# A change to a kernel

A Trainium2 kernel in raw Bass. Each change is traced through the code before it is run; then its result is given, and at the end why.

## The inputs

From the reference program:

~~~python
kernel_name = 'mk_macaron_d2_jaxref_r8_925d19'
~~~

The reference program's inputs, by name, type and shape:

~~~text
L0_attn_X: float32 [2, 1024, 128]
L0_attn_W_KQV: float32 [384, 128]
L0_attn_W_O: float32 [128, 128]
L0_ffn_weight_q: int8 [128, 128]
L0_ffn_weight_scale: float32 [128]
L0_ffn_bias: float32 [128]
L1_attn_w_q: float32 [16, 64, 128]
L1_attn_w_k: float32 [16, 64, 128]
L1_attn_w_v: float32 [16, 64, 128]
L1_attn_w_o: float32 [1024, 128]
L1_ffn_w_gate: int32 [384, 128]
L1_ffn_w_up: int32 [384, 128]
L1_ffn_w_down: int32 [128, 384]
~~~

## The kernel

This version passes the check below. Parts that the changes do not touch are left out, as marked.

~~~python
from contextlib import ExitStack
import concourse.bass as bass
from concourse import mybir
ALU = mybir.AluOpType
ACT = mybir.ActivationFunctionType
# ... lines 6 to 11 stand in the diff
B = 2
S = 1024
T = S // P
H = 16
D0 = P // H
D1 = 64
HID = 384
HC = HID // P
SLOTS = 8
# ... lines 21 to 26 stand in the diff
Q_EPS = 1e-6
MAGIC = 1.5 * 2.0**23
SCALE0 = float(D0) ** -0.5
SCALE1 = float(D1) ** -0.5
W_SCALE = 1.0 / 127.0
RING = 3
# ... lines 33 to 35 left out
def plan_units():
    units = []
# ... lines 38 to 46 left out
            units.append((("mm", s, b), "V"))
    int_ffn(0)
    for b in range(B):
        units.append((("turn", 1, b), "A"))
        for half in range(2):
            units.append((("qkv", b, half), "AV"))
# ... lines 53 to 58 stand in the diff
        units.append((("turn", 4, b), "A"))
    for b in range(B):
        units.append((("mm", 4, b), "V"))
    gated_ffn(5)
    return units
UNITS = plan_units()
UNIT_AT = {key: n for n, (key, _) in enumerate(UNITS)}
def filled(key):
    return UNIT_AT[key] + 1
def read_by(engine, n):
    return sum(engine in who for _, who in UNITS[: n + 1])
def grouped(widths):
    steps = []
# ... lines 72 to 77 left out
def group_steps(exps, maxes, turn_next, turn_after):
    steps = []
# ... lines 80 to 84 left out
    if turn_next:
        steps.append(("shifted_q", 1, None, "V"))
    if exps:
        steps.append(("heads", 0, None, "V"))
    if turn_after:
# ... lines 90 to 107 stand in the diff
        self.steps, self.times = steps, times
        self.before = after
        self.n0 = after.n0 + after.times * len(after.steps) if after else 0
        self.c0 = {e: (after.c0[e] + after.times * after.reads(e)) if after else 0 for e in "AV"}
        assert self.n0 % RING == 0 and (times == 1 or len(steps) % RING == 0)
    def reads(self, e, upto=None):
        return sum(s[-1] == e for s in self.steps[:upto])
    def filled(self, k, i):
        return self.n0 + k + 1 + i * len(self.steps)
    def read(self, e, k, i):
        return self.c0[e] + self.reads(e, k + 1) + i * self.reads(e)
    def bank(self, k):
        return 2 * ((self.n0 + k) % RING)
    def freed(self, k, i):
        if k >= RING:
            e = self.steps[k - RING][-1]
            return e, self.read(e, k - RING, i)
        back = RING - k
        last = self.before or self
        if self.before is None:
            return None
        if self.times > 1:
            assert [s[-1] for s in self.steps[-RING:]] == [s[-1] for s in last.steps[-RING:]]
        e = last.steps[-back][-1]
        later = sum(s[-1] == e for s in last.steps[len(last.steps) - back + 1 :])
        return e, self.c0[e] - later + i * self.reads(e)
GROUP_FIRST = Turn(
    [("k", 0, None, "A"), ("q", 0, None, "V")]
    + [("max", 0, m, "V") for m in MAX_STEPS]
    + [("shifted_q", 0, None, "V"), ("k", 1, None, "A"), ("q", 1, None, "V")]
)
GROUP_LOOP = Turn(2 * group_steps(True, True, True, True), (G - 2) // 2, GROUP_FIRST)
# ... lines 140 to 152 stand in the diff
PAIR_TURNS = pair_turns()
def macaron_block_kernel(nc, x, w_kqv, w_o0, w_int, w_scale, bias, w_q, w_k, w_v, w_o1, w_gate, w_up,
                         w_down, ident, mask_q, mask_k, head_mask, rope_cos, rope_sin, out):
    ctx = ExitStack()
    with ctx:
        def sb(name, shape, dt=F32):
            return ctx.enter_context(nc.sbuf_tensor(name, shape, dt))
        def sem(name):
            return ctx.enter_context(nc.semaphore(name))
        X = sb("X", [P, B, T, P])
# ... lines 163 to 169 left out
        big = sb("big", [P, 16384])
# ... lines 171 to 173 left out
        VS = sb("VS", [P, 2, T, GH, 32])
        OT = sb("OT", [P, S])
        acts = sb("acts", [P, G, T, GH * D0])
        stats = sb("stats", [P, 16, B, T])
        mx0 = sb("mx0", [P, T, GH])
# ... lines 179 to 185 stand in the diff
        wsc_s = sb("wsc_s", [P, P])
        bias_s = sb("bias_s", [P, P])
        wqkv1 = sb("wqkv1", [P, 3, H * D1])
        wo1_s = sb("wo1_s", [P, NP, P])
        wg_s = sb("wg_s", [P, 2, HID])
# ... lines 191 to 196 stand in the diff
        bigb = big[:, :].bitcast(BF16)
        Qs = bigb[:, 0:16384].rearrange("p (n t s c) -> p n t s c", n=B * NP, t=T, s=SLOTS)
        Ks = bigb[:, 16384:32768].rearrange("p (n t s c) -> p n t s c", n=B * NP, t=T, s=SLOTS)
        KT = work[:, :, :, :, :].rearrange("p w b t c -> p (w b t c)").bitcast(BF16).rearrange(
# ... lines 201 to 208 stand in the diff
            "p (r t h c) -> p r t h c", r=2, t=T, h=2)
        Y1 = OT[:, :].rearrange("p (t c) -> p t c", t=T)
        ws1 = sb("ws1", [P, 2, 2, P])
        prf = Pr[:, :, :, :].rearrange("p r h s -> p (r h s)")
        cosT = prf[:, 0:2048].rearrange("p (t c) -> p t c", t=T)
# ... lines 214 to 220 left out
        ps = ctx.enter_context(nc.psum_tensor("ps", [P, 8, 512], F32))
        def banks(b, n):
            return ps[:, b:b + n, :].rearrange("p a c -> p (a c)")
        def ubank(key):
            return 4 * (UNIT_AT[key] % 2)
        x_in, w_in, k_in = sem("x_in"), sem("w_in"), sem("k_in")
        wprep = sem("wprep")
        centred, squared, var_ready, sd_ready = sem("centred"), sem("squared"), sem("var_ready"), sem("sd_ready")
        norm_ready = sem("norm_ready")
        pe_unit, act_unit, dve_unit = sem("pe_unit"), sem("act_unit"), sem("dve_unit")
        split_done, dups_done, slots_set = sem("split_done"), sem("dups_done"), sem("slots_set")
        ring_filled, ring_act, ring_dve = sem("ring_filled"), sem("ring_act"), sem("ring_dve")
        ring_read = {"A": ring_act, "V": ring_dve}
        shift_ready, acts_laid = sem("shift_ready"), sem("acts_laid")
# ... lines 235 to 241 stand in the diff
        block = ctx.enter_context(nc.Block())
        x_v = x.rearrange("(b t p) c -> p b t c", b=B, t=T)
        o_v = out.rearrange("(b t p) c -> p b t c", b=B, t=T)
        @block.sync
        def _(sp):
            for b in range(B):
                sp.dma_start(X[:, b], x_v[:, b]).then_inc(x_in, 16)
# ... lines 249 to 252 left out
            for n, w in enumerate((w_q, w_k, w_v)):
                sp.dma_start(wqkv1[:, n, :], w).then_inc(w_in, 16)
            sp.dma_start(wo1_s[:], w_o1.rearrange("(n p) c -> p n c", p=P)).then_inc(w_in, 16)
            for b in range(B):
                sp.wait_ge(dve_unit, read_by("V", UNIT_AT[("mm", 5, b)]))
                sp.dma_start(o_v[:, b], X[:, b]).then_inc(out_done, 16)
# ... lines 259 to 262 left out
        def _(pool):
# ... lines 264 to 276 left out
            pool.wait_ge(act_unit, read_by("A", UNIT_AT[("qkv", B - 1, 1)]))
            stage_values(0, 0)
            stage_values(1, 1)
            with pool.Fori(1, G // 2) as i:
                for r in range(2):
# ... lines 282 to 311 stand in the diff
            for n, (dst, src) in enumerate(((raw_int, w_int), (wsc_s[:], w_scale), (bias_s[:], bias),
                                            (id_s[:], ident), (raw_masks[:, 0], mask_q),
                                            (raw_masks[:, 1], mask_k), (hm_s[:], head_mask),
                                            (raw_gu[:, 0, :], w_gate), (raw_gu[:, 1, :], w_up),
                                            (raw_d, w_down.rearrange("(n p) c -> p n c", p=P)))):
                act.dma_start(dst, src).then_inc(k_in, 16)
            def unit(key):
                act.wait_ge(pe_unit, filled(key))
# ... lines 320 to 325 left out
            def turned(s, b, dst, bf=False):
# ... lines 327 to 329 left out
                a.activation(dst, src, ACT.Copy).then_inc(act_unit, 1)
# ... lines 331 to 335 left out
            def gated(s):
                norm(s)
                for b in range(B):
                    turned(s, b, XT[:, b])
                    for c in range(HC):
                        key = ("up", s, b, c)
                        unit(key)
                        last = ("up", s, b, c - 2) if c >= 2 else ("up", s, b - 1, c + 1) if b else None
                        if last:
                            act.wait_ge(dve_unit, read_by("V", UNIT_AT[last]))
# ... lines 346 to 351 left out
            for b in range(B):
                turned(1, b, XT[:, b])
                for half in range(2):
# ... lines 355 to 358 left out
                    a.activation(V0[:, b * GB:(b + 1) * GB, t0:t0 + 4, :].rearrange("p g t c -> p t g c"),
                                 src.rearrange("p t (g c) -> p t g c", g=GB), ACT.Copy).then_inc(act_unit, 1)
# ... lines 361 to 368 left out
            def group_turn(turn, i, g0):
                base, par = g0
                done = 0
                for k, (kind, ahead, arg, reader) in enumerate(turn.steps):
# ... lines 373 to 377 left out
                    slot = banks(turn.bank(k), 2)
                    r = (par + done + ahead) % 2
                    if kind == "k":
                        act.wait_ge(ring_filled, turn.filled(k, i))
# ... lines 382 to 384 left out
                        ins.then_inc(ring_act, 1)
                    if kind == "exp":
                        t, j, n = arg
                        w = (T - t) * P
                        if j == 0:
                            act.wait_ge(pv0, T * (base + done) + t + 1)
                        act.wait_ge(ring_filled, turn.filled(k, i))
                        src = slot.rearrange("p (n c) -> p n c", n=n)[:, :, 0:w]
                        a.activation(Pr[:, t % 2, j:j + n, 0:w], src, ACT.Exp, scale=SCALE0).then_inc(ring_act, 1)
                        if t == T - 1:
                            act.wait_ge(pv0, T * (base + done + 1) + FREE)
                            a.activation(OT[:], banks(6, 2), ACT.Copy).then_inc(acc0_saved, 1)
# ... lines 397 to 401 left out
            act.wait_ge(ring_dve, GROUP_LAST.read("V", len(GROUP_LAST.steps) - 1, 0))
            for b in range(B):
                a.activation(D[:, b].rearrange("p t (g c) -> p t g c", g=GB),
                             acts[:, b * GB:(b + 1) * GB].rearrange("p g t c -> p t g c"), ACT.Copy).then_inc(acts_laid, 1)
            for b in range(B):
# ... lines 407 to 412 stand in the diff
            gated(3)
            norm(4)
            for b in range(B):
                turned(4, b, XT[:, b])
# ... lines 417 to 442 stand in the diff
            gated(5)
        @block.vector
        def _(dve):
            v = nc.vector
            steps = [0, None, 0]
            def link(ins):
                ins.then_inc(dve_step, 1)
                steps[0] += 1
# ... lines 451 to 456 stand in the diff
            def centre(s, b):
                link(v.reduce_sum(stats[:, 0, b, :], X[:, b], AX.X))
                link(v.tensor_scalar(stats[:, 1, b, :], stats[:, 0, b, :], 1.0 / P, None, ALU.mult))
                v.tensor_tensor(D[:, b], X[:, b], small(stats[:, 1, b, :]), ALU.subtract).then_inc(centred, 1)
            def variance(s, b):
# ... lines 462 to 485 left out
            def int_ffn(s):
# ... lines 487 to 495 left out
                for b in range(B):
                    key = ("mm", s, b)
                    dve.wait_ge(pe_unit, filled(key))
                    acc = banks(ubank(key), 2).rearrange("p (t c) -> p t c", t=T)
                    for t in range(T):
                        ins = v.scalar_tensor_tensor(W[:, b, t], acc[:, t], stats[:, 7, b, t:t + 1], wsc_s[:],
                                                     ALU.mult, ALU.mult)
                    ins.then_inc(dve_unit, 1)
                    dve.wait_ge(dve_unit, read_by("V", UNIT_AT[key]))
                    link(v.tensor_tensor(W[:, b], W[:, b], bias_s[:].unsqueeze(1).to_broadcast([P, T, P]), ALU.add))
                    link(v.tensor_tensor(X[:, b], X[:, b], W[:, b], ALU.add))
            def add_to_x(key, b, factor):
                dve.wait_ge(pe_unit, filled(key))
                acc = banks(ubank(key), 2).rearrange("p (t c) -> p t c", t=T)
                v.scalar_tensor_tensor(X[:, b], acc, factor, X[:, b], ALU.mult, ALU.add).then_inc(dve_unit, 1)
                dve.wait_ge(dve_unit, read_by("V", UNIT_AT[key]))
            def gated(s):
                norm(s)
                for b in range(B):
                    for c in range(HC):
                        key = ("up", s, b, c)
                        dve.wait_ge(act_unit, read_by("A", UNIT_AT[key]))
                        dve.wait_ge(pe_unit, filled(key))
                        v.tensor_tensor(ffn_h[:, c], ffn_g[:, c % 2 if b == 0 else (c + 1) % 2],
                                        banks(ubank(key) + 2, 2), ALU.mult).then_inc(dve_unit, 1)
# ... lines 521 to 526 stand in the diff
            link(v.tensor_scalar(wsc_s[:], wsc_s[:], 0.5, None, ALU.mult))
            link(v.tensor_scalar(bias_s[:], bias_s[:], 0.5, None, ALU.mult))
            v.tensor_scalar(wg_s[:], raw_gu, W_SCALE, None, ALU.mult).then_inc(wprep, 1)
            link(v.tensor_scalar(wd_s[:], raw_d, W_SCALE, None, ALU.mult))
            int_ffn(0)
            norm(1)
            dve.wait_ge(w_in, 16 * W_LOADS)
            for b in range(B):
                for half in range(2):
                    key = ("qkv", b, half)
                    dve.wait_ge(pe_unit, filled(key))
                    dve.wait_ge(act_unit, read_by("A", UNIT_AT[key]))
# ... lines 539 to 545 left out
                    v.tensor_tensor(r2[:, :, :, 1], pairs[:, :, :, 0], sp[:, :, :, 1], ALU.mult).then_inc(dve_unit, 1)
                    dve.wait_ge(dve_unit, read_by("V", UNIT_AT[key]))
                    link(v.tensor_tensor(R, R, R2, ALU.add))
                    for n, (stack, parts) in enumerate(((Ks, K_PARTS), (Qs, Q_PARTS))):
                        rest = R[:, :, n * P:(n + 1) * P].rearrange("p t (n c) -> p t n c", n=NP)
                        view = stack[:, b * NP:(b + 1) * NP, t0:t0 + 4]
                        for part in range(3):
                            dst = view[:, :, :, parts.index(part), :].rearrange("p n t c -> p t n c")
                            ins = v.tensor_copy(dst, rest)
                            if part < 2:
# ... lines 556 to 561 stand in the diff
                    if reader != "V":
                        continue
                    dve.wait_ge(ring_filled, turn.filled(k, i))
                    slot = banks(turn.bank(k), 2)
                    if kind == "max":
                        t, j, n = arg
                        src = slot.rearrange("p (n c) -> p n c", n=n)[:, :, 0:(t + 1) * P]
                        v.tensor_reduce(mx0[:, t, j:j + n], src, AX.X, ALU.max, negate=True).then_inc(ring_dve, 1)
                        if (t, j + n) == (T - 1, GH):
                            dve.wait_ge(ring_dve, turn.read("V", k, i))
# ... lines 572 to 579 left out
                    if kind in ("q", "shifted_q"):
                        dst = QT if kind == "q" else QmT
                        v.tensor_copy(dst[:], slot.bitcast(BF16).rearrange("p (n s) -> p n s", n=2)).then_inc(ring_dve, 1)
                    if kind == "heads":
                        src = slot.rearrange("p (t h c) -> p t h c", t=T, h=GH)
                        link(v.reciprocal(rs0[:], src[:, :, :, D0]))
                        v.tensor_tensor(acts[:, base + done].rearrange("p t (h d) -> p t h d", h=GH),
                                        src[:, :, :, 0:D0], rs0[:].unsqueeze(3).to_broadcast([P, T, GH, D0]),
                                        ALU.mult).then_inc(ring_dve, 1)
                        done += 1
            def looped(times, links, body):
                start = steps[0]
                with dve.Fori(0, times) as i:
                    steps[1:] = [i, links]
                    body(i)
                assert steps[0] == start + links, (steps[0] - start, links)
                steps[:] = [start + links * times, None, 0]
            group_turn(GROUP_FIRST, 0, 0, 0)
            looped(GROUP_LOOP.times, 10, lambda i: group_turn(GROUP_LOOP, i, 2 * i, 2 * i + 1))
# ... lines 599 to 609 stand in the diff
                    acc = ps[:, 6:8, 0:4 * VW].rearrange("p a (t c) -> p a t c", t=4)
                    rs = rs1[:, h].rearrange("p (a t) -> p a t", a=2)
                    link(v.reciprocal(rs, acc[:, :, :, D1]))
                    v.tensor_tensor(Y1[:, :, h * D1:(h + 1) * D1].rearrange("p (a t) c -> p a t c", a=2),
# ... lines 614 to 648 stand in the diff
        @block.tensor
        def _(pe):
            te = nc.tensor
            def unit(key, ring=None):
                n = UNIT_AT[key]
                if n >= 2:
                    for e, s in (("A", act_unit), ("V", dve_unit)):
                        if e in UNITS[n - 2][1]:
                            pe.wait_ge(s, read_by(e, n - 2))
                if ring:
                    for e in "AV":
                        pe.wait_ge(ring_read[e], ring.read(e, len(ring.steps) - 1, 0))
                return ubank(key)
            def turn_half(key, src, ident_ap, bf=False, ring=None):
                b0 = unit(key, ring)
                for t in range(T):
                    if bf:
                        dst = banks(b0, 1).bitcast(BF16)[:, t * P:(t + 1) * P]
                    else:
                        dst = banks(b0, 2)[:, t * P:(t + 1) * P]
                    ins = te.transpose(dst, src(t), ident_ap)
                ins.then_inc(pe_unit, 1)
            def int_ffn(s):
                for b in range(B):
# ... lines 673 to 675 left out
                    b0 = unit(key)
                    pe.wait_ge(act_unit, read_by("A", UNIT_AT[("turn", s, b)]))
# ... lines 678 to 680 left out
                    ins.then_inc(pe_unit, 1)
            def gated(s):
                for b in range(B):
                    pe.wait_ge(norm_ready, B * s + b + 1)
                    turn_half(("turn", s, b), lambda t: D[:, b, t], id_s[:])
                    for c in range(HC):
                        key = ("up", s, b, c)
                        b0 = unit(key)
                        pe.wait_ge(act_unit, read_by("A", UNIT_AT[("turn", s, b)]))
# ... lines 690 to 693 left out
                        ins.then_inc(pe_unit, 1)
                    key = ("mm", s, b)
                    b0 = unit(key)
                    pe.wait_ge(dve_unit, read_by("V", UNIT_AT[("up", s, b, HC - 1)]))
# ... lines 698 to 701 left out
                    ins.then_inc(pe_unit, 1)
# ... lines 703 to 706 left out
            for b in range(B):
                pe.wait_ge(norm_ready, B * 1 + b + 1)
                turn_half(("turn", 1, b), lambda t: D[:, b, t], id_s[:])
                for half in range(2):
                    key = ("qkv", b, half)
                    b0 = unit(key)
# ... lines 713 to 723 left out
            def scores(slot, off, lhsT, rhs, w, mask, mask_at):
                for c in range(0, w, 512):
                    n = min(512, w - c)
                    diag = c <= mask_at < c + n
                    ins = te.matmul(slot[:, off + c:off + c + n], lhsT, rhs[:, c:c + n], start=True, stop=not diag)
                    if diag:
                        ins = te.matmul(slot[:, off + mask_at:off + mask_at + P], idb_s[:], mask[:],
                                        start=False, stop=True)
                return ins
            def group_turn(turn, i, base, par):
                done = 0
                waiting = None
# ... lines 736 to 751 left out
                for k, (kind, ahead, arg, reader) in enumerate(turn.steps):
                    g = base + done + ahead
                    r = (par + done + ahead) % 2
                    if kind == "exp" and arg[:2] == (0, 0):
                        last = [q for q in range(k) if turn.steps[q][0] == "shifted_q"]
                        if last:
                            pe.wait_ge(ring_dve, turn.read("V", last[-1], i))
                        else:
                            pe.wait_ge(ring_dve, turn.c0["V"] + i * turn.reads("V"))
                    if kind == "max" and arg[:2] == (0, 0):
                        last = [q for q in range(k) if turn.steps[q][0] == "q"]
                        for e in "AV":
                            if last:
                                pe.wait_ge(ring_read[e], turn.read(e, last[-1], i))
                            else:
                                pe.wait_ge(ring_read[e], turn.c0[e] + i * turn.reads(e))
                    if kind == "heads":
                        pe.wait_ge(acc0_saved, base + done + 1)
                    if kind == "shifted_q":
                        pe.wait_ge(shift_ready, g + 1)
                    slot = free_slot(turn, k, i)
# ... lines 773 to 782 left out
                    if kind in ("k", "q", "shifted_q"):
                        te.sem_inc(pe_gate, 1)
                        src = Ks if kind == "k" else Qs
                        dst = slot.bitcast(BF16)
# ... lines 787 to 794 left out
                    ins.then_inc(ring_filled, 1)
                    nxt = turn.steps[k + 1][0] if k + 1 < len(turn.steps) else None
                    if waiting and (kind == "exp" or nxt == "heads"):
                        weigh(*waiting)
                        waiting = None
                    if kind == "exp" and arg[1] + arg[2] == GH:
                        waiting = (arg[0], turn.read("A", k, i))
                        if nxt == "heads":
                            weigh(*waiting)
                            waiting = None
                    if kind == "heads":
                        done += 1
            for n in range(2):
                u = UNIT_AT[("qkv", B - 1, 1)] - n
                pe.wait_ge(act_unit, read_by("A", u))
                pe.wait_ge(dve_unit, read_by("V", u))
# ... lines 811 to 816 left out
            for b in range(B):
                pe.wait_ge(acts_laid, b + 1)
                turn_half(("acts", b), lambda t: D[:, b, t], id_s[:], ring=GROUP_LAST)
                key = ("mm", 1, b)
                b0 = unit(key)
                pe.wait_ge(act_unit, read_by("A", UNIT_AT[("acts", b)]))
                for t in range(T):
# ... lines 824 to 829 stand in the diff
                pe.wait_ge(norm_ready, B * 4 + b + 1)
                turn_half(("turn", 4, b), lambda t: D[:, b, t], id_s[:])
            def pair_turn(turn, i, pair, first_pair, b, par=0):
                done = 0
                waiting = None
                def weigh(h, t, read, r, n):
                    pe.wait_ge(ring_act, read)
# ... lines 837 to 842 left out
                                        skip_group_check=True)
                    ins.then_inc(pv1, 1)
                def read_before(e, k, kinds):
                    last = [q for q in range(k) if turn.steps[q][0] in kinds]
                    if last:
# ... lines 848 to 900 stand in the diff
                        done += 1
            for b, (first, loop, last) in enumerate(PAIR_TURNS):
                if b == 0:
# ... lines 904 to 913 stand in the diff
                key = ("mm", 4, b)
                b0 = unit(key, last)
                for t in range(T):
                    for n in range(NP):
                        ins = te.matmul(banks(b0, 2)[:, t * P:(t + 1) * P], YT[:, n, t * P:(t + 1) * P],
                                        wo1_s[:, n], start=n == 0, stop=n == NP - 1)
                ins.then_inc(pe_unit, 1)
# ... lines 921 to 941 left out
def kernel(L0_attn_X, L0_attn_W_KQV, L0_attn_W_O, L0_ffn_weight_q, L0_ffn_weight_scale, L0_ffn_bias,
# ... lines 943 to 965 left out
    args = [nc.dram_tensor(f"in_{n}_dram", a.shape, mybir.dt.from_np(a.dtype), kind="ExternalInput").ap()
            for n, a in arrays.items()]
    args.append(nc.dram_tensor("out_0_dram", (B * S, P), F32, kind="ExternalOutput").ap())
# ... lines 969 to 971 left out
~~~

## The check

Each version is built for the chip and then run in the instruction-level simulator with its race detector on. The run must end, and the outputs must be finite and agree with the reference within bounds. A version can fail by a data race, a semaphore race, a deadlock, NaN or inf, wrong values, a read of memory that it has not written, or a refusal by the build. The simulator fills memory that was never written with NaN and refuses most reads of bytes that still belong to an earlier tile.

## Change 1, to the kernel above

~~~diff
--- before.py
+++ after.py
@@ -6,6 +6,7 @@
 AX = mybir.AxisListType
 F32 = mybir.dt.float32
 BF16 = mybir.dt.bfloat16
+F16 = mybir.dt.float16
 I32 = mybir.dt.int32
 I64 = mybir.dt.int64
 P = 128
@@ -21,6 +22,8 @@
 GH = 4
 G = B * H // GH
 GB = H // GH
+SHIFT_TOP, SHIFT_LOW = 2.0**14, 2.0**3
+QK_BOUND = 4096.0
 VW = 66
 NP = H // 2
 LN_EPS = 1e-5
@@ -53,6 +56,7 @@
     for b in range(B):
         units.append((("acts", b), "A"))
         units.append((("mm", 1, b), "V"))
+    units.append((("wscale",), "V"))
     int_ffn(2)
     gated_ffn(3)
     for b in range(B):
@@ -90,18 +94,24 @@
         steps.append(("k", 1, None, "A"))
         steps.append(("q", 1, None, "V"))
     return steps
-def pair_steps(project_next):
+def pair_steps(exps, maxes, project):
     steps = []
     for h in range(2):
-        steps += [("max", h, t, "V") for t in range(T)]
-        if h == 1:
-            steps.append(("shift", 0, None, "A"))
-    steps += [("exp", 0, t, "A") for t in range(T)]
-    steps.insert(len(steps) - T + 2, ("shift", 1, None, "A"))
-    if project_next:
-        steps += [("proj_q", 0, None, "A"), ("proj_k", 0, None, "V"), ("proj_v", 0, None, "V")]
-    steps += [("exp", 1, t, "A") for t in range(T)]
-    steps += [("yT", 0, None, "V"), ("yT", 1, None, "V")]
+        for t in range(T):
+            if exps:
+                steps.append(("exp", h, t, "A"))
+            if maxes and (h, t) == (1, 1):
+                steps.append(("shift", 0, None, "A"))
+            if maxes:
+                steps.append(("max", h, t, "V"))
+    if project:
+        steps += [("proj_q", 2, None, "V"), ("proj_k", 2, None, "V")]
+    if maxes:
+        steps.insert(len(steps) if exps else len(steps) - 2, ("shift", 1, None, "A"))
+    if project:
+        steps.append(("proj_v", 2, None, "V"))
+    if exps:
+        steps += [("yT", 0, None, "V"), ("yT", 1, None, "V")]
     return steps
 class Turn:
     def __init__(self, steps, times=1, after=None):
@@ -140,13 +150,13 @@
 GROUP_LAST = Turn(
     group_steps(True, True, True, False) + group_steps(True, False, False, False), 1, GROUP_LOOP
 )
-PROJECT = [("proj_q", 0, None, "A"), ("proj_k", 0, None, "V"), ("proj_v", 0, None, "V")]
+PROJECT = [("proj_q", 1, None, "V"), ("proj_k", 1, None, "V"), ("proj_v", 1, None, "V")]
 def pair_turns():
     turns, after = [], GROUP_LAST
     for _ in range(B):
-        first = Turn(PROJECT, 1, after)
-        loop = Turn(2 * pair_steps(True), (NP - 2) // 2, first)
-        last = Turn(pair_steps(True) + pair_steps(False), 1, loop)
+        first = Turn(PROJECT + pair_steps(False, True, True), 1, after)
+        loop = Turn(2 * pair_steps(True, True, True), (NP - 2) // 2, first)
+        last = Turn(pair_steps(True, True, False) + pair_steps(True, False, False), 1, loop)
         turns.append((first, loop, last))
         after = last
     return turns
@@ -179,7 +189,12 @@
         mr0 = sb("mr0", [P, 2, T, GH])
         rs0 = sb("rs0", [P, T, GH])
         mx1 = sb("mx1", [P, 2, T])
+        sh1 = sb("sh1", [P, 2, T, 2], F16)
         rs1 = sb("rs1", [P, 2, T])
+        wmax = sb("wmax", [P, 2])
+        wsum = sb("wsum", [P, 2])
+        qk_scale = sb("qk_scale", [P, 2])
+        exp_scale = sb("exp_scale", [P, 1])
         wkqv_s = sb("wkqv_s", [P, 3 * P])
         wo0_s = sb("wo0_s", [P, P])
         wint_s = sb("wint_s", [P, P], BF16)
@@ -191,6 +206,8 @@
         wd_s = sb("wd_s", [P, HC, P])
         id_s = sb("id_s", [P, P])
         idb_s = sb("idb_s", [P, P], BF16)
+        idh_s = sb("idh_s", [P, P], F16)
+        ones_s = sb("ones_s", [P, P])
         mq_s = sb("mq_s", [P, P], BF16)
         mk_s = sb("mk_s", [P, P], BF16)
         hm_s = sb("hm_s", [P, 2])
@@ -201,8 +218,9 @@
             "p (r h s) -> p r h s", r=2, h=GH)
         QT = ffn_h[:, 0].bitcast(BF16).rearrange("p (n s) -> p n s", n=2)
         QmT = ffn_h[:, 1].bitcast(BF16).rearrange("p (n s) -> p n s", n=2)
-        Q1 = big[:, 0:4096].rearrange("p (r h s) -> p r h s", r=2, h=2)
-        K1 = big[:, 4096:8192].rearrange("p (r h s) -> p r h s", r=2, h=2)
+        bigh = big[:, :].bitcast(F16)
+        QK = bigh[:, 0:16384].rearrange("p (m r h s) -> p m r h s", m=4, r=2, h=2)
+        Q1, K1, Q2, K2 = (QK[:, m] for m in range(4))
         YT = big[:, 8192:16384].rearrange("p (n s) -> p n s", n=NP)
         Pr1 = Pr[:, 0, 0:2, :]
         VA = Pr[:, 1, :, :].rearrange("p a s -> p (a s)")[:, 0:2 * T * 2 * VW].rearrange(
@@ -235,7 +253,10 @@
         v_staged, vs_set = sem("v_staged"), sem("vs_set")
         pv0, acc0_saved = sem("pv0"), sem("acc0_saved")
         pv1, acc1_saved = sem("pv1"), sem("acc1_saved")
-        rows_set, q_cleared, w_staged = sem("rows_set"), sem("q_cleared"), sem("w_staged")
+        rows_set, w_staged = sem("rows_set"), sem("w_staged")
+        wmax_ready, scale_ready, w_scaled = sem("wmax_ready"), sem("scale_ready"), sem("w_scaled")
+        high_done = sem("high_done")
+        shift1_ready = sem("shift1_ready")
         dve_step = sem("dve_step")
         pe_gate = sem("pe_gate")
         out_done = sem("out_done")
@@ -282,30 +303,35 @@
                     pool.wait_ge(pv0, T * (2 * i + r - 1) + FREE)
                     stage_values(2 * i + r, r)
             pool.wait_ge(ring_filled, GROUP_LAST.filled(len(GROUP_LAST.steps) - 1, 0))
-            g.memset(Q1[D1:P, 0], 0.0).then_inc(q_cleared, 1)
-            g.memset(Q1[D1:P, 1], 0.0).then_inc(q_cleared, 1)
-            g.memset(K1[D1:P], 0.0).then_inc(rows_set, 1)
+            g.memset(Q2[D1:P], 0.0)
+            g.memset(K2[D1:P], 0.0).then_inc(rows_set, 1)
             pool.wait_ge(rows_set, 1)
-            g.memset(K1[D1:D1 + 1], 1.0).then_inc(rows_set, 1)
+            g.memset(K2[D1:D1 + 2], SHIFT_LOW).then_inc(rows_set, 1)
+            pool.wait_ge(rows_set, 2)
+            g.memset(K2[D1:D1 + 1], SHIFT_TOP).then_inc(rows_set, 1)
             pool.wait_ge(pv0, T * G + FREE)
-            pool.wait_ge(rows_set, 2)
+            pool.wait_ge(rows_set, 3)
             g.memset(VA[:, :, :, :, D1:D1 + 1].rearrange("p r t h c -> p (r t h) c"), 1.0).then_inc(rows_set, 1)
             def stage_weights(pair, r):
                 g.tensor_copy(ws1[:, r], wqkv1[:, 0:2, bass.ds(pair * P, P)]).then_inc(w_staged, 1)
             def weights_of(turn, k, i, pair, r):
                 pool.wait_ge(ring_filled, turn.filled(k, i))
                 stage_weights(pair, r)
-            n = len(pair_steps(True))
-            proj_k = [k for k, s in enumerate(pair_steps(True)) if s[0] == "proj_k"][0]
+            pool.wait_ge(w_scaled, 1)
+            proj_k = {turn: [k for k, s in enumerate(turn.steps) if s[0] == "proj_k"]
+                      for turns in PAIR_TURNS for turn in turns}
             for b, (first, loop, last) in enumerate(PAIR_TURNS):
                 if b == 0:
                     stage_weights(0, 0)
-                else:
-                    weights_of(PAIR_TURNS[b - 1][2], proj_k, 0, 0, 0)
-                stage_weights(1, 1)
-                with pool.Fori(0, loop.times) as i:
+                    stage_weights(1, 1)
+                weights_of(first, proj_k[first][0], 0, 2, 0)
+                weights_of(first, proj_k[first][1], 0, 3, 1)
+                with pool.Fori(0, loop.times - 1) as i:
                     for r in range(2):
-                        weights_of(loop, r * n, i, 2 * i + 2 + r, r)
+                        weights_of(loop, proj_k[loop][r], i, 2 * i + 4 + r, r)
+                if b + 1 < B:
+                    for r in range(2):
+                        weights_of(loop, proj_k[loop][r], loop.times - 1, r, r)
         @block.scalar
         def _(act):
             a = nc.scalar
@@ -407,6 +433,9 @@
                 key = ("acts", b)
                 unit(key)
                 a.activation(XT[:, b], banks(ubank(key), 2), ACT.Copy).then_inc(act_unit, 1)
+            act.wait_ge(scale_ready, 1)
+            a.activation(wqkv1[:, 0], wqkv1[:, 0], ACT.Copy, scale=qk_scale[:, 0:1])
+            a.activation(wqkv1[:, 1], wqkv1[:, 1], ACT.Copy, scale=qk_scale[:, 1:2]).then_inc(w_scaled, 1)
             norm(2)
             for b in range(B):
                 turned(2, b, XQT[:, b], True)
@@ -417,26 +446,26 @@
             def pair_turn(turn, i, pair, first_pair, par=0):
                 done = 0
                 for k, (kind, h, t, reader) in enumerate(turn.steps):
-                    here = (par + done) % 2
-                    if reader == "A":
+                    slot = banks(turn.bank(k), 2)
+                    if kind in ("proj_q", "proj_k"):
                         act.wait_ge(ring_filled, turn.filled(k, i))
-                        slot = banks(turn.bank(k), 2)
-                        if kind == "proj_q":
-                            nxt = (here + 1) % 2 if turn.steps is not PROJECT else 0
-                            a.activation(Q1[0:D1, nxt, 0], slot[0:D1], ACT.Copy)
-                            a.activation(Q1[0:D1, nxt, 1], slot[D1:P], ACT.Copy).then_inc(ring_act, 1)
-                        if kind == "shift":
-                            a.activation(Q1[D1:D1 + 1, here, h], slot[0:1], ACT.Copy).then_inc(ring_act, 1)
-                        if kind == "exp":
-                            w = (T - t) * P
-                            act.wait_ge(pv1, T * (2 * (pair + first_pair + done) + h) + t + 1)
-                            a.activation(Pr1[:, t % 2, 0:w], slot[:, 0:w], ACT.Exp, scale=SCALE1).then_inc(ring_act, 1)
+                        dst, r = Q1 if kind == "proj_q" else K1, (par + done + h) % 2
+                        a.activation(dst[0:D1, r, 0], slot[0:D1], ACT.Copy)
+                        a.activation(dst[0:D1, r, 1], slot[D1:P], ACT.Copy).then_inc(high_done, 1)
+                    if kind == "shift":
+                        act.wait_ge(ring_filled, turn.filled(k, i))
+                        a.activation(Q2[D1:D1 + 2, (par + done + 1) % 2, h], slot.bitcast(F16)[D1:D1 + 2, 0:S],
+                                     ACT.Copy).then_inc(ring_act, 1)
+                    if kind == "exp":
+                        w = (T - t) * P
+                        act.wait_ge(pv1, T * (2 * (first_pair + pair + done) + h) + t + 1)
+                        act.wait_ge(ring_filled, turn.filled(k, i))
+                        a.activation(Pr1[:, t % 2, 0:w], slot[:, 0:w], ACT.Exp,
+                                     scale=exp_scale[:, 0:1]).then_inc(ring_act, 1)
                     if kind == "yT" and h == 1:
                         done += 1
             for b, (first, loop, last) in enumerate(PAIR_TURNS):
-                if b == 0:
-                    act.wait_ge(rows_set, 3)
-                pair_turn(first, 0, 0, b * NP, 1)
+                pair_turn(first, 0, -1, b * NP, 1)
                 with act.Fori(0, loop.times) as i:
                     pair_turn(loop, i, 2 * i, b * NP)
                 pair_turn(last, 0, NP - 2, b * NP)
@@ -451,6 +480,7 @@
                 dve.wait_ge(dve_step, steps[0] if steps[1] is None else steps[0] + steps[1] * steps[2])
             def small(ap):
                 return ap.unsqueeze(2).to_broadcast([P, T, P])
+            v.memset(ones_s[:], 1.0)
             v.sem_inc(pv0, FREE)
             v.sem_inc(pv1, FREE)
             dve.wait_ge(x_in, 16 * B)
@@ -521,6 +551,7 @@
                     add_to_x(("mm", s, b), b, 0.5)
             dve.wait_ge(k_in, 16 * 10)
             v.tensor_copy(idb_s[:], id_s[:])
+            v.tensor_copy(idh_s[:], id_s[:])
             v.tensor_copy(mq_s[:], raw_masks[:, 0])
             v.tensor_copy(mk_s[:], raw_masks[:, 1])
             v.tensor_copy(wint_s[:], raw_int.bitcast(I32).rearrange("p (c two) -> p c two", two=2)[:, :, 0]).then_inc(wprep, 1)
@@ -556,6 +587,9 @@
                                 link(ins)
                                 link(v.tensor_tensor(rest, rest, dst, ALU.subtract))
                     ins.then_inc(split_done, 1)
+            v.tensor_reduce(wmax[:, 0:1], wqkv1[:, 0], AX.X, ALU.max, apply_absolute_value=True)
+            v.tensor_reduce(wmax[:, 1:2], wqkv1[:, 1], AX.X, ALU.max,
+                            apply_absolute_value=True).then_inc(wmax_ready, 1)
             def group_turn(turn, i, base, next_group):
                 done = 0
                 for k, (kind, ahead, arg, reader) in enumerate(turn.steps):
@@ -599,11 +633,23 @@
             group_turn(GROUP_LAST, 0, G - 2, G - 1)
             for b in range(B):
                 add_to_x(("mm", 1, b), b, 1.0)
+            dve.wait_ge(pe_unit, filled(("wscale",)))
+            v.tensor_scalar(wsum[:], ps[:, ubank(("wscale",)), 0:2], 1e-15, None, ALU.max).then_inc(dve_unit, 1)
+            dve.wait_ge(dve_unit, read_by("V", UNIT_AT[("wscale",)]))
+            link(v.reciprocal(wsum[:], wsum[:]))
+            link(v.tensor_scalar(wsum[:], wsum[:], QK_BOUND / float(P) ** 0.5, None, ALU.mult))
+            link(v.tensor_scalar(qk_scale[:].bitcast(I32), wsum[:].bitcast(I32), 0x7F800000, None,
+                                 ALU.bitwise_and))
+            link(v.tensor_tensor(exp_scale[:], qk_scale[:, 0:1], qk_scale[:, 1:2], ALU.mult))
+            link(v.reciprocal(exp_scale[:], exp_scale[:]))
+            link(v.tensor_scalar(exp_scale[:], exp_scale[:], SCALE1, None, ALU.mult))
+            v.sem_inc(scale_ready, 1)
             int_ffn(2)
             gated(3)
             norm(4)
             def pair_turn(turn, i, pair, first_pair, par=0):
                 done = 0
+                owed = False
                 def weighted(h):
                     n = 2 * (first_pair + pair + done) + h
                     dve.wait_ge(pv1, T * (n + 1) + FREE)
@@ -614,35 +660,50 @@
                                     acc[:, :, :, 0:D1], rs.unsqueeze(3).to_broadcast([P, 2, 4, D1]),
                                     ALU.mult).then_inc(acc1_saved, 1)
                 for k, (kind, h, t, reader) in enumerate(turn.steps):
-                    here = (par + done) % 2
                     if kind == "exp" and (h, t) == (1, 1):
                         weighted(0)
-                    if kind == "yT" and h == 0:
+                    if kind == "exp":
+                        owed = h == 1
+                    if owed and (kind == "proj_k" or kind == "yT"):
                         weighted(1)
-                        v.memset(Q1[D1:D1 + 1, here], 0.0).then_inc(q_cleared, 1)
+                        owed = False
                     if reader == "V":
                         dve.wait_ge(ring_filled, turn.filled(k, i))
                         slot = banks(turn.bank(k), 2)
-                        nxt = (here + 1) % 2
+                        r = (par + done + h) % 2
                         if kind == "max":
                             v.tensor_reduce(mx1[:, h, t:t + 1], slot[:, 0:(t + 1) * P], AX.X, ALU.max,
                                             negate=True).then_inc(ring_dve, 1)
-                        if kind == "proj_k":
-                            v.tensor_copy(K1[0:D1, nxt, 0], slot[0:D1])
-                            v.tensor_copy(K1[0:D1, nxt, 1], slot[D1:P]).then_inc(ring_dve, 1)
+                            if t == T - 1:
+                                dve.wait_ge(ring_dve, turn.read("V", k, i))
+                                link(v.tensor_scalar(mx1[:, h], mx1[:, h], 1 / SHIFT_TOP, None, ALU.mult))
+                                link(v.tensor_copy(sh1[:, h, :, 0], mx1[:, h]))
+                                link(v.tensor_tensor(mx1[:, h], mx1[:, h], sh1[:, h, :, 0], ALU.subtract))
+                                v.tensor_scalar(sh1[:, h, :, 1], mx1[:, h], SHIFT_TOP / SHIFT_LOW, None,
+                                                ALU.mult).then_inc(shift1_ready, 1)
+                        if kind in ("proj_q", "proj_k"):
+                            n = 2 * (first_pair + pair + done + h) + (2 if kind == "proj_k" else 1)
+                            dve.wait_ge(high_done, n)
+                            high = Q1 if kind == "proj_q" else K1
+                            for head in range(2):
+                                low = Q2[0:D1, r, head] if kind == "proj_q" else K1[D1:P, r, head]
+                                v.tensor_tensor(low, slot[head * D1:(head + 1) * D1], high[0:D1, r, head],
+                                                ALU.subtract)
+                            copy = Q1[D1:P, r] if kind == "proj_q" else K2[0:D1, r]
+                            v.tensor_copy(copy, high[0:D1, r]).then_inc(ring_dve, 1)
+                        if kind == "proj_v":
+                            v.tensor_copy(VA[:, r, :, :, 0:D1],
+                                          slot.rearrange("p (t h c) -> p t h c", t=T, h=2)).then_inc(ring_dve, 1)
                         if kind == "yT":
                             v.tensor_copy(YT[:, bass.ds(pair + done, 1), 512 * h:512 * h + 512].rearrange(
                                 "p n s -> p (n s)"), slot[:, 0:512]).then_inc(ring_dve, 1)
-                        if kind == "proj_v":
-                            v.tensor_copy(VA[:, nxt, :, :, 0:D1],
-                                          slot.rearrange("p (t h c) -> p t h c", t=T, h=2)).then_inc(ring_dve, 1)
                     if kind == "yT" and h == 1:
                         done += 1
             for b, (first, loop, last) in enumerate(PAIR_TURNS):
                 if b == 0:
-                    dve.wait_ge(rows_set, 3)
-                pair_turn(first, 0, 0, b * NP, 1)
-                looped(loop.times, 4, lambda i: pair_turn(loop, i, 2 * i, b * NP))
+                    dve.wait_ge(rows_set, 4)
+                pair_turn(first, 0, -1, b * NP, 1)
+                looped(loop.times, 16, lambda i: pair_turn(loop, i, 2 * i, b * NP))
                 pair_turn(last, 0, NP - 2, b * NP)
                 add_to_x(("mm", 4, b), b, 1.0)
             gated(5)
@@ -824,6 +885,9 @@
                     ins = te.matmul(banks(b0, 2)[:, t * P:(t + 1) * P], XT[:, b, t * P:(t + 1) * P], wo0_s[:],
                                     start=True, stop=True)
                 ins.then_inc(pe_unit, 1)
+            b0 = unit(("wscale",))
+            pe.wait_ge(wmax_ready, 1)
+            te.matmul(ps[:, b0, 0:2], ones_s[:], wmax[:], start=True, stop=True).then_inc(pe_unit, 1)
             int_ffn(2)
             gated(3)
             for b in range(B):
@@ -848,53 +912,67 @@
                         pe.wait_ge(ring_read[e], turn.read(e, last[-1], i))
                     else:
                         pe.wait_ge(ring_read[e], turn.c0[e] + i * turn.reads(e))
+                def products(kind, r, h, t, slot):
+                    c0, w = (0, (t + 1) * P) if kind == "max" else (t * P, (T - t) * P)
+                    at = t * P if kind == "max" else 0
+                    for c in range(0, w, 512):
+                        n = min(512, w - c)
+                        diag = c <= at < c + n
+                        tile, cols = slice(t * P, (t + 1) * P), slice(c0 + c, c0 + c + n)
+                        if kind == "max":
+                            ins = te.matmul(slot[:, c:c + n], Q1[:, r, h, tile], K1[:, r, h, cols],
+                                            start=True, stop=not diag)
+                        else:
+                            te.matmul(slot[:, c:c + n], K1[:, r, h, tile], Q1[:, r, h, cols],
+                                      start=True, stop=False)
+                            ins = te.matmul(slot[:, c:c + n], K2[:, r, h, tile], Q2[:, r, h, cols],
+                                            start=False, stop=not diag)
+                        if diag:
+                            ins = te.matmul(slot[:, at:at + P], idb_s[:], (mq_s if kind == "max" else mk_s)[:],
+                                            start=False, stop=True)
+                    return ins
                 for k, (kind, h, t, reader) in enumerate(turn.steps):
-                    r = (par + done) % 2
-                    nxt = (r + 1) % 2
+                    here = (par + done) % 2
                     whole = first_pair + pair + done
                     if kind == "max" and (h, t) == (0, 0):
-                        read_before("A", k, ("proj_q",))
                         read_before("V", k, ("proj_v",))
-                        pe.wait_ge(q_cleared, whole + 1)
                     if kind == "shift":
-                        last = [q for q in range(k) if turn.steps[q][:3] == ("max", h, T - 1)][-1]
-                        pe.wait_ge(ring_dve, turn.read("V", last, i))
+                        pe.wait_ge(shift1_ready, 2 * (whole + 1) + h + 1)
                     if kind == "exp" and t == 0:
-                        last = [q for q in range(k) if turn.steps[q][:2] == ("shift", h)][-1]
-                        pe.wait_ge(ring_act, turn.read("A", last, i))
+                        read_before("A", k, ("shift",))
                     if kind == "proj_q":
-                        pe.wait_ge(w_staged, whole + 2 if turn.steps is not PROJECT else whole + 1)
+                        pe.wait_ge(w_staged, whole + h + 1)
                     if kind == "yT" and h == 0:
                         pe.wait_ge(acc1_saved, 2 * whole + 2)
                     slot = free_slot(turn, k, i)
                     if kind == "max":
-                        ins = scores(slot, 0, Q1[:, r, h, t * P:(t + 1) * P], K1[:, r, h], (t + 1) * P, mq_s, t * P)
+                        ins = products(kind, (here + 1) % 2, h, t, slot)
                     if kind == "exp":
-                        ins = scores(slot, 0, K1[:, r, h, t * P:(t + 1) * P], Q1[:, r, h, t * P:], (T - t) * P,
-                                     mk_s, 0)
+                        ins = products(kind, here, h, t, slot)
                     if kind == "shift":
+                        te.sem_inc(pe_gate, 1)
                         for q in range(T):
-                            ins = te.transpose(slot[0:1, q * P:(q + 1) * P], mx1[:, h, q:q + 1], id_s[:])
+                            ins = te.transpose(slot.bitcast(F16)[D1:D1 + 2, q * P:(q + 1) * P], sh1[:, h, q],
+                                               idh_s[:])
                     if kind in ("proj_q", "proj_k"):
                         for n in range(2):
-                            ins = te.matmul(slot[:, 512 * n:512 * n + 512], ws1[:, nxt, int(kind == "proj_k")],
+                            ins = te.matmul(slot[:, 512 * n:512 * n + 512], ws1[:, (here + h) % 2, int(kind == "proj_k")],
                                             XT[:, b, 512 * n:512 * n + 512], start=True, stop=True)
                     if kind == "proj_v":
-                        cols = (pair + done + 1) * P if turn.steps is not PROJECT else 0
                         for q in range(T):
                             ins = te.matmul(slot[:, q * P:(q + 1) * P], XT[:, b, q * P:(q + 1) * P],
-                                            wqkv1[:, 2, bass.ds(cols, P)], start=True, stop=True)
+                                            wqkv1[:, 2, bass.ds((pair + done + h) * P, P)], start=True, stop=True)
                     if kind == "yT":
                         for q in range(4):
                             ins = te.transpose(slot[:, q * P:(q + 1) * P], Y1[:, 4 * h + q], id_s[:])
                     ins.then_inc(ring_filled, 1)
-                    after = turn.steps[k + 1][0] if k + 1 < len(turn.steps) else None
-                    if waiting:
+                    after = turn.steps[k + 1][:2] if k + 1 < len(turn.steps) else None
+                    if waiting and (kind in ("exp", "proj_q") or after in (("shift", 1), ("yT", 0))):
                         weigh(*waiting)
                         waiting = None
                     if kind == "exp":
-                        waiting = (h, t, turn.read("A", k, i), r, 2 * whole + h)
-                        if after == "yT":
+                        waiting = (h, t, turn.read("A", k, i), here, 2 * whole + h)
+                        if after == ("yT", 0):
                             weigh(*waiting)
                             waiting = None
                     if kind == "yT" and h == 1:
@@ -904,10 +982,10 @@
                     for n in range(2):
                         u = UNIT_AT[("turn", 4, B - 1)] - n
                         pe.wait_ge(act_unit, read_by("A", u))
-                    pe.wait_ge(rows_set, 3)
+                    pe.wait_ge(rows_set, 4)
                 else:
                     pe.wait_ge(dve_unit, read_by("V", UNIT_AT[("mm", 4, b - 1)]))
-                pair_turn(first, 0, 0, b * NP, b, 1)
+                pair_turn(first, 0, -1, b * NP, b, 1)
                 with pe.Fori(0, loop.times) as i:
                     pair_turn(loop, i, 2 * i, b * NP, b)
                 pair_turn(last, 0, NP - 2, b * NP, b)
~~~

### Trace

1. The diff in order.
 - F16, `SHIFT_TOP`, `SHIFT_LOW` and `QK_BOUND` are added, and a unit `("wscale",)` read by V.
 - `pair_steps(exps, maxes, project)` runs the exps of one pair beside the maxes of the next; `PROJECT` and `pair_turns` follow.
 - New SBUF: `sh1`, `wmax`, `wsum`, `qk_scale`, `exp_scale`, `idh_s`, `ones_s`. `big` now holds fp16 Q1, K1, Q2, K2.
 - Semaphores: `q_cleared` goes; `wmax_ready`, `scale_ready`, `w_scaled`, `high_done`, `shift1_ready` come.
 - Pool: memsets of Q2 and K2, `rows_set` up to 4, new staging of `ws1`.
 - ACT: scales `wqkv1`, writes the high halves, the shift rows and the exps.
 - DVE: maxima of weights, scales, residuals, the split shift, `proj_v`.
 - PE: one wscale matmul, `products`, an fp16 transpose, new waits.

2. Ring lengths. `pair_steps(False, True, True)` has 16 max, 2 shift and 3 proj, 21; with PROJECT, 24. The full form has 16 + 16 + 2 + 3 + 2 = 39, doubled 78. The last turn has 36 + 18 = 54. All divide by 3, so the `n0 % RING` assertion holds. In `freed`, the loop needs equal readers at the tails: the first turn ends proj_q, proj_k, proj_v (V V V) and the loop ends proj_v, yT, yT (V V V). The assertion closes.

3. Layout. `bigh[:, 0:16384]` in fp16 is fp32 columns 0 to 8191, and 4·2·2·1024 = 16384. YT begins at 8192, so nothing overlaps. New SBUF totals about 1 KiB per partition.

4. wscale. Units run acts 1, mm 1, wscale, so `unit` waits for acts 1 read by A. `v.memset(ones_s[:], 1.0)` has no increment; is it done when PE reads? `wmax_ready` sits on a much later DVE instruction, behind waits in DVE's FIFO, so it closes. DVE reads bank `ubank` after `filled`, increments `dve_unit` in unit order, and links the chain to `exp_scale`. ACT takes `scale_ready` after acts, and DVE gives it without waiting for anything that ACT issues behind that wait; there is no cycle. `wqkv1` is read by the reductions before `scale_ready` and by Pool after `w_scaled`; PE reads only slice 2, which is unscaled.

5. Bitwise operand. `0x7F800000` on an I32 view keeps the exponent of positive fp32, hence a power of two. The Trainium skill's page on scalar operands says that an immediate in raw-bit mode is a raw 32-bit pattern, so the operation fits. The power of two is at most the bound, so highs stay within 4096 for rows whose norm is at most sqrt(128).

6. Pool rows. Q2's memset has no increment, then K2's gives 1, LOW 2, TOP 3, VA 4, with waits between overlapping K2 writes. Can Q2's zeros be late? Each Pool core reaches K2's share after its own Q2 share, and an instruction completes when all eight cores are done, so `rows_set` covers it. ACT's removed wait: its first write of Q1 follows `ring_filled` from a PE that waited for 4. Closed.

7. Staging. For b = 0, pairs 0 and 1 are staged, then 2 and 3 behind the first turn's two proj_k, then i = 0, 1 stage 4 to 7, and trip 2 stages the next batch's 0 and 1. PE waits `whole + h + 1`: first -1 + 1 + 1 = 1, then 2; loop i = 0 gives 3, 4; i = 2 gives 7, 8; b = 1 starts at 9. `ws1` index `(here + h) % 2` is 0, 1, matching.

8. `high_done`. ACT adds one per projection. DVE awaits 1, 2 for pair 0, 3, 4 for pair 1, then 2(2i+2)+1 in the loop, 5 at i = 0; at b = 1 it is 17. ACT increments in that order, so each wait has one meeting increment. DVE reads the slot only afterwards, so both engines do not share the bank at once, and its ring increment also covers ACT's read.

9. Slots of Q1, K1, Q2, K2. In the loop with par 0, exps use slot 0 for pair 2i, maxes slot 1 for 2i+1, and the projection of 2i+2 writes slot 0. Could it overwrite exp operands? ACT waits for proj_q filled, issued after all exp matmuls; the Trainium skill's TensorE page says matmuls complete in program order. DVE writes follow `high_done`. The next max waits for proj_v by `read_before("V", ...)`: in the first half no proj_v precedes, so it takes all V reads of the previous turn. Safe.

10. VA. proj_v overwrites `VA[:, r]` of the pair just weighed. `weighted(1)` runs at proj_k through `owed` and awaits `pv1` for all eight weighs; PE issues the last weigh right after proj_q. The overwrite is ordered, and DVE's wait is reachable.

11. Shift. DVE gives two `shift1_ready` per pair; PE awaits `2 * (whole + 1) + h + 1`, first 1 and 2, loop i = 0 first half 3 and 4. max(0,7) precedes shift 0, and max(1,7) precedes shift 1, so there is no cycle. The transpose writes fp16 at partitions 64 and 65, 2048 bytes, one bank, pairs aligned; input, identity and output are all F16. ACT copies partitions 64, 65 to Q2's rows 64, 65, and exp waits for the last shift, or for all A reads of the earlier turn.

12. Could weighing stall? exp(0,7) is weighed after exp(1,0) fills; DVE's `weighted(0)` at exp(1,1) follows max(1,0), and PE's weigh(1,0), after exp(1,1), has what it needs. In the last turn `("shift", 1)` or `("yT", 0)` flushes the held weigh. ACT's exp t needs weigh t-2, issued by then. The body of `weigh` is partly left out.

13. Links. Per pair: two `weighted` and 2·3 in the shift split, 8; two pairs give 16, as `looped(loop.times, 16, ...)` asserts.

14. Operands. The subtraction takes one PSUM and one SBUF input, so the two-SBUF quadrant rule does not apply. Its output at partition 64 comes from inputs at 0 or 64, starts at quadrant boundaries. Pool touches no PSUM.

15. Values. Q1·K1 over 128 rows gives high·high plus high_q·low_k; K2·Q2 adds high_k·low_q and the shift, TOP·top + LOW·low, where the low part is scaled by 2^14/2^3. The omitted low·low is near 2^-22 relative. The mask is added unscaled to scaled scores; its magnitude stands in left-out lines, so that point stays open.

16. Weighing up. Every new handoff has a matching count. The riskiest access is the overwrite of Q1 and VA slot 0 behind the running exps, closed by proj_q's ring fill and by `weighted(1)` at proj_k. What remains is mask magnitude and acceptance of operand forms. The forecast is a pass.

Verdict before the run: it passes the check (chance of passing: 75 in 100).

### Result

The version passed the check.

## Why change 1 passed

A near version failed with a data race:

~~~text
RaceCondition: Serialization hazard (Pool instruction with Q7 core 0 writing SBUF partitions 64-79 then Pool instruction with Q7 core 4 writing SBUF partitions 64-79): the earlier instruction is Pool instruction #21 and engine Pool is only synchronized with Pool instructions through #20 when the current instruction issues; two Q7 cores both reading, or both writing, the same 16 SBUF partitions at the same time can corrupt data and hang the Pool engine (seen on trn2 hardware). Make the Pool engine wait for the earlier instruction's completion before it issues the current one.
Earlier instruction:
[cut]
~~~

From that version to this one:

~~~diff
--- before.py
+++ after.py
@@ -311,4 +311,5 @@
             g.memset(K2[D1:D1 + 1], SHIFT_TOP).then_inc(rows_set, 1)
             pool.wait_ge(pv0, T * G + FREE)
+            pool.wait_ge(rows_set, 3)
             g.memset(VA[:, :, :, :, D1:D1 + 1].rearrange("p r t h c -> p (r t h) c"), 1.0).then_inc(rows_set, 1)
             def stage_weights(pair, r):
~~~

The fragile place is Pool's short run of memsets. `g.memset(K2[D1:D1 + 1], SHIFT_TOP)` starts at partition 64, so its Q7 core 0 writes partitions 64-79. The next memset, on `VA[:, :, :, :, D1:D1 + 1]`, starts at partition 0, so there core 4 serves 64-79.

The bytes differ: K2 lies in `big`, VA in `Pr`. The message states the rule that decides: two Q7 cores must not both write the same 16 partitions at once, and Pool has to wait for the earlier instruction's completion. The Trainium skill's GPSIMD page agrees that consecutive Pool instructions are no barrier between cores.

`pool.wait_ge(rows_set, 3)` gives that wait, since the SHIFT_TOP memset makes the third `rows_set` increment. The near version differs only by lacking it. Its message names core 0, then core 4, on 64-79, with Pool synchronized through #20. Instruction #21 is likely the SHIFT_TOP memset, as `pool.wait_ge(rows_set, 2)` already covers the LOW one. The remaining `pool.wait_ge(pv0, T * G + FREE)` follows another semaphore and says nothing of that memset.

The old kernel had the same protection in `pool.wait_ge(rows_set, 2)`, when the ones memset was the second increment. Q2's and K2's memsets all start at 64, so their core maps agree.

On a chip. No chip run of this version is shown, and a pass in the simulator leaves that open.

The trace in hindsight. The pass was reached without its closest call. Step 6 walked the same memsets, but by bytes ("waits between overlapping K2 writes"); it never asked which core serves partitions 64-79 when the start moves from 64 to 0, nor named the wait before the VA memset. Step 16 put the greatest risk at Q1 and VA slot 0, another place.

The counts stand on recount: 24, 78 and 54 steps, staging waits 1 to 8 and then 9, `high_done` 5 and 17, 16 links. The run settles, for the simulator, the mask magnitude left open in step 15 and the operand forms in steps 5, 11 and 14. Step 12 rested partly on the left-out body of `weigh`.

To carry over. When a change adds or reorders neighbouring Pool instructions whose operands start at different partitions, work out which Q7 core serves each 16 partitions in both, and look for a wait on the earlier one's completion even where the bytes are disjoint.
